# Softplus of the step size computed on quarter-width tiles and spread by matmul; last three modulation rows packed into one PSUM bank by column tiles

A Trainium2 kernel in raw Bass, reviewed for correctness before it was run.

## The reference

~~~python
import numpy as np
import jax
import jax.numpy as jnp
def _softmax(x, axis=-1):
    return jax.nn.softmax(x, axis=axis)
def _gelu(x):
    return jax.nn.gelu(x, approximate=True)
def _silu(x):
    return jax.nn.silu(x)
def _sigmoid(x):
    return jax.nn.sigmoid(x)
def _layernorm(x, axis=-1, eps=1e-05):
    m = jnp.mean(x, axis=axis, keepdims=True)
    v = jnp.var(x, axis=axis, keepdims=True)
    return (x - m) / jnp.sqrt(v + eps)
def _scatter_add(tgt, idx, src, axis=0):
    return tgt.at[idx].add(src)
def _segment_sum(src, seg, n):
    return jax.ops.segment_sum(src, seg, n)
kernel_name = 'mk_adaln_d1_jaxref_r4_3e8f2e'
def setup_inputs(seed: int=0):
    np.random.seed(seed)
    _w = jnp.asarray
    def _L0_attn_setup():
        import jax, jax.numpy as jnp
        import numpy as np
        from jax import lax
        def _causal_depthwise_conv(x, conv_w, conv_b):
            K = conv_w.shape[-1]
            xc = jnp.transpose(x, (0, 2, 1))
            xc = jnp.pad(xc, ((0, 0), (0, 0), (K - 1, 0)))
            D = xc.shape[1]
            y = lax.conv_general_dilated(xc, conv_w, window_strides=(1,), padding='VALID', dimension_numbers=('NCH', 'OIH', 'NCH'), feature_group_count=D)
            y = y + conv_b[None, :, None]
            return jnp.transpose(y, (0, 2, 1))
        key = jax.random.key(seed)
        ks = jax.random.split(key, 7)
        B, L, Dm, S, K = (4, 1024, 512, 128, 4)
        s = 0.02
        x = jax.random.normal(ks[0], (B, L, Dm), dtype=jnp.float32)
        Wxproj = jax.random.normal(ks[1], (2 * S + 1, Dm), dtype=jnp.float32) * s
        Winproj = jax.random.normal(ks[2], (S, Dm), dtype=jnp.float32) * s
        Woutproj = jax.random.normal(ks[3], (Dm, S), dtype=jnp.float32) * s
        conv_w = jax.random.normal(ks[4], (Dm, 1, K), dtype=jnp.float32) * 0.5
        conv_b = jax.random.normal(ks[5], (Dm,), dtype=jnp.float32) * 0.02
        A_log = jnp.log(jnp.arange(1, S + 1, dtype=jnp.float32))
        D = jnp.ones((Dm,), dtype=jnp.float32)
        return {'x': x, 'Wxproj': Wxproj, 'Winproj': Winproj, 'Woutproj': Woutproj, 'conv_w': conv_w, 'conv_b': conv_b, 'A_log': A_log, 'D': D}
    _L0_attn_in = _L0_attn_setup()
    def _L0_ffn_setup():
        import jax, jax.numpy as jnp
        import numpy as np
        DIM = 512
        HIDDEN = 2048
        NUM_EXPERTS = 2
        BATCH, SEQ = (4, 256)
        key = jax.random.key(seed)
        k1, k2, k3, k4 = jax.random.split(key, 4)
        x = jax.random.normal(k1, (BATCH, SEQ, DIM), dtype=jnp.float32)
        w_router = jax.random.normal(k2, (NUM_EXPERTS, DIM), dtype=jnp.float32) * (1.0 / np.sqrt(DIM))
        w_fc = jax.random.normal(k3, (NUM_EXPERTS, HIDDEN, DIM), dtype=jnp.float32) * (1.0 / np.sqrt(DIM))
        w_proj = jax.random.normal(k4, (NUM_EXPERTS, DIM, HIDDEN), dtype=jnp.float32) * (1.0 / np.sqrt(HIDDEN))
        return {'x': x, 'w_router': w_router, 'w_fc': w_fc, 'w_proj': w_proj}
    _L0_ffn_in = _L0_ffn_setup()
    _L0_c = _w((lambda *s: np.random.randn(*s).astype(np.float32) * 0.05)(4, 512))
    _L0_wmod = _w((lambda *s: np.random.randn(*s).astype(np.float32) * 0.05)(512, 6 * 512) * 512 ** (-0.5))
    _d = {'L0_attn_x': _L0_attn_in['x'], 'L0_attn_Wxproj': _L0_attn_in['Wxproj'], 'L0_attn_Winproj': _L0_attn_in['Winproj'], 'L0_attn_Woutproj': _L0_attn_in['Woutproj'], 'L0_attn_conv_w': _L0_attn_in['conv_w'], 'L0_attn_conv_b': _L0_attn_in['conv_b'], 'L0_attn_A_log': _L0_attn_in['A_log'], 'L0_attn_D': _L0_attn_in['D'], 'L0_ffn_w_router': _L0_ffn_in['w_router'], 'L0_ffn_w_fc': _L0_ffn_in['w_fc'], 'L0_ffn_w_proj': _L0_ffn_in['w_proj'], 'L0_c': _L0_c, 'L0_wmod': _L0_wmod}
    _x0 = _d['L0_attn_x']
    _d['L0_attn_x'] = jax.random.normal(jax.random.fold_in(jax.random.key(seed), 1), (4, 512, 512), dtype=_x0.dtype)
    del _x0
    return _d
def reference(L0_attn_x, L0_attn_Wxproj, L0_attn_Winproj, L0_attn_Woutproj, L0_attn_conv_w, L0_attn_conv_b, L0_attn_A_log, L0_attn_D, L0_ffn_w_router, L0_ffn_w_fc, L0_ffn_w_proj, L0_c, L0_wmod):
    def _L0_attn_ref(x, Wxproj, Winproj, Woutproj, conv_w, conv_b, A_log, D):
        import jax, jax.numpy as jnp
        import numpy as np
        from jax import lax
        def _causal_depthwise_conv(x, conv_w, conv_b):
            K = conv_w.shape[-1]
            xc = jnp.transpose(x, (0, 2, 1))
            xc = jnp.pad(xc, ((0, 0), (0, 0), (K - 1, 0)))
            D = xc.shape[1]
            y = lax.conv_general_dilated(xc, conv_w, window_strides=(1,), padding='VALID', dimension_numbers=('NCH', 'OIH', 'NCH'), feature_group_count=D)
            y = y + conv_b[None, :, None]
            return jnp.transpose(y, (0, 2, 1))
        S = A_log.shape[0]
        x_conv = _causal_depthwise_conv(x, conv_w, conv_b)
        ssm_params = jnp.einsum('bld,pd->blp', x, Wxproj)
        Bmat = ssm_params[..., :S]
        Cmat = ssm_params[..., S:2 * S]
        delta = jax.nn.softplus(ssm_params[..., 2 * S:])
        A = -jnp.exp(A_log)
        deltaA = jnp.exp(A[None, None, :] * delta)
        x_state = jnp.einsum('bld,sd->bls', x_conv, Winproj)
        Bu = delta * Bmat * x_state
        def combine(c1, c2):
            a1, b1 = c1
            a2, b2 = c2
            return (a1 * a2, a2 * b1 + b2)
        _, h = lax.associative_scan(combine, (deltaA, Bu), axis=1)
        h_mod = Cmat * h
        out = jnp.einsum('bls,ds->bld', h_mod, Woutproj) + D[None, None, :] * x_conv
        return out
    def _L0_ffn_ref(x, w_router, w_fc, w_proj):
        import jax, jax.numpy as jnp
        import numpy as np
        DIM = 512
        HIDDEN = 2048
        NUM_EXPERTS = 2
        BATCH, SEQ = (4, 256)
        bsz, seq, dim = x.shape
        num_experts = w_router.shape[0]
        x_flat = x.reshape(-1, dim)
        logits = x_flat @ w_router.T
        probs = jax.nn.softmax(logits, axis=-1)
        top_idx = jnp.argmax(probs, axis=-1)
        top_weight = jnp.take_along_axis(probs, top_idx[:, None], axis=1)[:, 0]
        h = jnp.einsum('nd,ehd->enh', x_flat, w_fc)
        a = jnp.square(jnp.where(h >= 0, h, 0.5 * h))
        expert_out = jnp.einsum('enh,edh->end', a, w_proj)
        mask = (top_idx[None, :] == jnp.arange(num_experts)[:, None]).astype(x.dtype)
        out = jnp.einsum('end,en->nd', expert_out, mask * top_weight[None, :])
        return out.reshape(bsz, seq, dim)
    x = L0_attn_x
    mod = (_silu(L0_c) @ L0_wmod).reshape(L0_c.shape[0], 6, 1, -1)
    sa, ca, ga, sb, cb, gb = (mod[:, 0], mod[:, 1], mod[:, 2], mod[:, 3], mod[:, 4], mod[:, 5])
    ga = (2 * (ga >= 0) - 1) * jnp.maximum(jnp.abs(ga), 0.25)
    gb = (2 * (gb >= 0) - 1) * jnp.maximum(jnp.abs(gb), 0.25)
    h = _layernorm(x, axis=-1) * (1 + ca) + sa
    x = x + ga * _L0_attn_ref(h, L0_attn_Wxproj, L0_attn_Winproj, L0_attn_Woutproj, L0_attn_conv_w, L0_attn_conv_b, L0_attn_A_log, L0_attn_D)
    h = _layernorm(x, axis=-1) * (1 + cb) + sb
    x = x + gb * _L0_ffn_ref(h, L0_ffn_w_router, L0_ffn_w_fc, L0_ffn_w_proj)
    return x
_drawn_inputs = setup_inputs
def setup_inputs(seed=0):
    import zlib
    import numpy as np
    out = dict(_drawn_inputs(seed))
    spreads = {'L0_attn_D': (1.0, 0.6)}
    factors = {'L0_attn_Wxproj': 8.0,
     'L0_attn_Winproj': 8.0,
     'L0_attn_Woutproj': 7.459,
     'L0_attn_conv_b': 8.0,
     'L0_attn_A_log': 8.0,
     'L0_ffn_w_router': 8.0,
     'L0_ffn_w_fc': 8.0,
     'L0_ffn_w_proj': 8.0}
    for name, (base, spread) in spreads.items():
        noise = np.random.default_rng([zlib.crc32(name.encode()), seed]).standard_normal(out[name].shape)
        drawn = base * np.exp(spread * noise) if base else spread * noise
        out[name] = jnp.asarray(drawn.astype(out[name].dtype))
    for name, factor in factors.items():
        out[name] = (out[name] * factor).astype(out[name].dtype)
    return out
~~~

## The kernel before

This version passed the check below.

Parts that the change does not touch are left out, as marked.

~~~python
import concourse.bass as bass
from concourse import mybir
import numpy as np
from contextlib import ExitStack
F32 = mybir.dt.float32
F32R = mybir.dt.float32r
I32 = mybir.dt.int32
U32 = mybir.dt.uint32
ALU = mybir.AluOpType
ACT = mybir.ActivationFunctionType
P = 128
NB = 4
L = 512
DM = 512
S = 128
TAPS = 4
PAD = TAPS - 1
HID = 2048
NE = 2
TOK = NB * L
KT = DM // P
TJ = L // P
UNITS = (4, 4, 4, 3, 2)
NU = len(UNITS)
FIRST = (0, 4, 8, 12, 15)
NSUB = sum(UNITS)
WIDE = max(UNITS)
ROWS = NSUB * P
HB = 256
NHB = HID // HB
HM = HB // P
CH = 8
META = 4
XRING = 3
EPS = 1e-5
NO_TOKEN = 2 * TOK - 1
LEFT = 2 * WIDE
# ... lines 38 to 49 left out
NOUT = len(assigned(0))
CHANGES = sum(a != b for k in range(LEFT) for a, b in zip(assigned(k), assigned(k + 1)))
class Steps:
    def __init__(self, eng, sem):
        self.eng, self.sem, self.n = eng, sem, 0
    def mark(self, ins):
        ins.then_inc(self.sem, 1)
        self.n += 1
        return self.n
# ... lines 59 to 67 left out
def build(nc, x, cT, wmod, wx, win, wout, conv_w, conv_b, A_log, Dvec, router_rows, wffn, out):
    with ExitStack() as ctx:
# ... lines 70 to 72 left out
        def sem(name):
            return ctx.enter_context(nc.semaphore(name))
        def psum(name):
            return ctx.enter_context(nc.psum_tensor(name, [P, 512], F32))
        CHB = CH * 512 * 4
# ... lines 78 to 80 left out
        XSB = KT * ROWS * 4
        o_acc = o_xs + 2 * XSB
        AB = HM * WIDE * P * 4
# ... lines 84 to 96 left out
        DIRECT = FIRST[2]
        SLOT = DM * 4
        RAW_SLOTS, HALF = CHB // SLOT, CHB // SLOT // 2
# ... lines 100 to 108 left out
        ZB = TJ * DM * 4
# ... lines 110 to 114 left out
        limit = [o_const]
        def take(name, shape, dt=F32):
            o = cur[0]
            cur[0] += (int(np.prod(shape[1:])) * 4 + 31) // 32 * 32
# ... lines 119 to 122 left out
        def x_row(b, j):
            return x_in[:, b, j, :] if b < XRING else x3[:, j, :]
        eabs = take("eabs", [P, L])
        Bu = junk = eabs
        w1 = take("w1", [P, L])
        dA = w1
        lw = take("lw", [P, L])
        delta = lw
        hs = take("hs", [P, L])
        hT = [take("hT0", [P, KT, L + PAD]), at("hT1", [P, KT, L + PAD], F32, o_wlo)]
        perm = take("perm", [P, TJ, P])
        xc = take("xc", [P, 2, KT, L])
        diag = take("diag", [P, 2, KT, P])
        wx_sb = take("wx_sb", [P, KT, 2 * S + 1])
# ... lines 137 to 146 left out
        wout_sb = const("wout_sb", [P, DM])
        ident = const("ident", [P, P])
        before = const("before", [P, P])
        ones = const("ones", [P, P])
        colidx = const("colidx", [P, P])
        gap = const("gap", [P, META])
        wdb = const("wdb", [P, KT, P])
        c_sb = const("c_sb", [P, KT * NB])
        sc = const("sc", [P, KT * NB])
        sct = const("sct", [P, KT * NB])
        cw = const("cw", [P, KT, TAPS])
        cb = const("cb", [P, KT])
        Dv = const("Dv", [P, KT])
# ... lines 160 to 225 left out
        GATES = (*range(DIRECT, NSUB - 2), *range(DIRECT))
# ... lines 227 to 234 left out
        ga_dram = nc.dram_tensor("ga_rows", [NB, DM], F32, kind="Internal").ap()
        gb_dram = nc.dram_tensor("gb_rows", [NB, DM], F32, kind="Internal").ap()
        scal_dram = nc.dram_tensor("router_sums", [NB * 2], F32, kind="Internal").ap()
        wd_dram = nc.dram_tensor("router_rows_scaled", [NB, DM], F32, kind="Internal").ap()
        meta_dram = nc.dram_tensor("sorted_rows", [ROWS, META], F32, kind="Internal").ap()
# ... lines 240 to 261 left out
        s_const = sem("pool_consts")
        s_dconst = sem("dve_consts")
        s_sil = sem("silu_exp_done")
        s_silu = sem("silu_ready")
        s_cols = sem("mod_columns_ready")
        s_mm = sem("mod_row_done")
        s_wdb = sem("delta_weights_ready")
        s_Dga = sem("D_ga_ready")
        s_diag = sem("diagonals_ready")
        s_wg = sem("out_weights_ready")
        s_rw = [sem(f"mod_row_ready{r}") for r in range(6)]
        s_mc = sem("mod_row_turned")
        s_gar = sem("ga_row_ready")
# ... lines 275 to 293 left out
        s_pb = sem("B_C_products_done")
        s_px = sem("state_product_done")
        s_ab = sem("abs_ready")
        s_u = sem("exp_minus_abs_ready")
        s_w1 = sem("one_plus_u_ready")
        s_lw = sem("log_ready")
        s_dl = sem("delta_ready")
        s_dA = sem("decay_ready")
        s_bu = sem("Bu_ready")
        s_hm = sem("state_ready")
        s_y = sem("mixer_output_done")
        s_x2 = sem("x2_ready")
        s_ve2 = sem("expert_stats_ready")
# ... lines 307 to 345 left out
        s_yu = sem("y_used")
        s_or = sem("out_row_ready")
        NBLK = NB * TJ
        FROM_BACK = ROWS - P
        out_bank = (pO[0], pO[1], pX, pB)
        ORDER = (1, 2, 3, 0)
        row_bank = (pO[0], pX, pO[0], pT[0], pT[1], pO[1])
        col_bank = (pO[1], pO[1], pO[1], pT[0], pT[1])
        place_bank = [(pT[0], pT[1], pT[0], pT[1])] * (NB - 1) + [(pD, pX, pO[0], pO[1])]
        block = ctx.enter_context(nc.Block())
        @block.sync
        def _(sp):
            def load_wmod(n, row):
                sp.dma_start(wm[n][:, :, :], wmod[row]).then_inc(s_wm[n], 16)
            def load_x(b):
                sp.dma_start(x_in[:, b] if b < XRING else x3[:, :, :], x[b]).then_inc(s_x[b], 16)
            sp.dma_start(c_sb[:, :], cT).then_inc(s_c, 16)
            load_wmod(0, 1)
# ... lines 364 to 367 left out
            for dst, src in ((wx_sb[:, :, :], wx), (win_sb[:, :, :], win), (wout_sb[:, :], wout)):
                sp.dma_start(dst, src).then_inc(s_wt, 16)
            sp.dma_start(router[:, :, :], router_rows.partition_broadcast(NB)).then_inc(s_wr, 16)
            load_wmod(2, 2)
# ... lines 372 to 379 left out
            for b in range(NB):
                sp.dma_start(ga_bc[:, b, :], ga_dram[b].partition_broadcast(P)).then_inc(s_gbc, 16)
            sp.wait_ge(s_mm, 4)
            load_x(3)
            sp.wait_ge(s_wdr, 1)
# ... lines 385 to 553 left out
        def _(act):
            def guess1(b):
                act.wait_ge(s_zz, b + 1)
                act.activation(lnv[:, :], ve[:, :], ACT.Ln).then_inc(s_l0, 1)
                act.wait_ge(s_l0, b + 1)
                act.activation(r0[:, :], lnv[:, :], ACT.Exp, scale=-0.5).then_inc(s_r0, 1)
            def mod_row_copy(r):
                act.wait_ge(s_mm, r + 1)
                if r in (2, 3):
                    act.wait_ge(s_mc, r - 1)
                if r == 4:
                    act.wait_ge(s_gar, 1)
                if r == 5:
                    act.wait_ge(s_mc, 4)
                    act.wait_ge(s_wdr, 1)
                act.activation(mod_row[r % 2][:, :], row_bank[r][0:NB, :], ACT.Identity,
                               bias=1.0 if r in (0, 3) else 0.0).then_inc(s_rw[r], 1)
            def normalize1(b):
                act.wait_ge(s_rs, b + 1)
                if b >= 2:
                    act.wait_ge(s_mm, b - 1)
                for j in range(TJ):
                    act.activation(z[b][:, j, :], x_row(b, j), ACT.Identity, bias=nm[:, j:j + 1],
                                   scale=rs[:, j:j + 1]).then_inc(s_z, 1)
            def modulate1(b, ks):
                if ks[0] == 0:
                    wait(act, s_cv, KT * (b - 1))
                    wait(act, s_pb, 2 * (b - 1))
                for k in ks:
                    act.wait_ge(s_zT, KT * b + k + 1)
                    act.activation(hT[b % 2][:, k, PAD:PAD + L], pT[k % 2][:, :], ACT.Identity,
                                   bias=cols[:, 0, k, b:b + 1], scale=cols[:, 1, k, b:b + 1]).then_inc(s_hT, 1)
            def last_tap(b, ks):
                if ks[0] == 0:
                    wait(act, s_y, TJ * (b - 1))
                for k in ks:
                    act.wait_ge(s_hT, KT * b + k + 1)
                    act.activation(xc[:, b % 2, k, :], hT[b % 2][:, k, PAD:PAD + L], ACT.Identity,
                                   bias=cb[:, k:k + 1], scale=cw[:, k, PAD:TAPS]).then_inc(s_y0, 1)
            def exp_minus_abs(b):
                act.wait_ge(s_pd, b + 1)
                wait(act, s_hm, b)
                wait(act, s_q, TJ * (b - 1))
                act.activation(eabs[:, :], pD[:, :], ACT.Abs).then_inc(s_ab, 1)
                act.wait_ge(s_ab, b + 1)
                act.activation(eabs[:, :], eabs[:, :], ACT.Exp, scale=-1.0).then_inc(s_u, 1)
            def log_part(b):
                act.wait_ge(s_w1, 2 * b + 2)
                act.activation(lw[:, :], w1[:, :], ACT.Ln).then_inc(s_lw, 1)
            def decay(b):
                act.wait_ge(s_dl, b + 1)
                act.activation(dA[:, :], delta[:, :], ACT.Exp, scale=Acol[:, 0:1]).then_inc(s_dA, 1)
            def guess2(b):
                act.wait_ge(s_ve2, b + 1)
                act.activation(lnv2[:, :], ve2[:, :], ACT.Ln).then_inc(s_l2, 1)
                act.wait_ge(s_l2, b + 1)
                act.activation(r02[:, :], lnv2[:, :], ACT.Exp, scale=-0.5).then_inc(s_r2, 1)
            def normalize2(b):
                act.wait_ge(s_rs2, b + 1)
# ... lines 613 to 615 left out
                for j in range(TJ):
                    act.activation(z2[:, j, :], res[:, b % 2, j, :], ACT.Identity, bias=nm2[:, j:j + 1],
                                   scale=rs2[:, j:j + 1]).then_inc(s_z2, 1)
            def margin_exp(b):
                act.wait_ge(s_al, b + 1)
                act.activation(eal[:, :], al[:, :], ACT.Exp, scale=-1.0).then_inc(s_ea, 1)
            def diagonals(b):
                wait(act, s_y, TJ * (b - 1))
                for k in range(KT):
                    act.activation(diag[:, b % 2, k, :], ident[:, :], ACT.Identity, scale=Dga[:, k, b:b + 1]).then_inc(s_diag, 1)
            def split_first(cs):
                act.wait_ge(s_mm, 6)
                for c in cs:
                    act.wait_ge(s_raw[c // 4], 16)
                    act.activation(Whi[:, 0, c, :], raw[:, c, :], ACT.Copy).then_inc(s_whi, 1)
            def place(b, js=range(TJ)):
                act.wait_ge(s_off, b + 1)
                if b == 0 and 0 in js:
                    act.wait_ge(s_wg, NB)
                    act.wait_ge(s_mm, 5)
                    act.wait_ge(s_cols, 4)
                    act.wait_ge(s_wds, 16)
                    act.wait_ge(s_sms, 2)
                for j in js:
# ... lines 640 to 645 left out
                    for k in range(KT):
                        act.activation(XSfull[:, k, bass.ds(first, P)], place_bank[b][j][:, P * k:P * k + P], ACT.Identity,
                                       bias=cols[:, 4, k, b:b + 1], scale=cols[:, 3, k, b:b + 1]).then_inc(s_e0, 1)
                    if b < NB - 1:
                        act.wait_ge(s_e0, KT * (n + 1))
                        act.activation(XSfull[:, :, bass.ds(first + (FROM_BACK - P * n), P)],
                                       XSfull[:, :, bass.ds(first, P)], ACT.Copy).then_inc(s_e1, 1)
            act.preload_act_table_set("natural_log_exp_and_others")
            act.wait_ge(s_c, 16)
            act.activation(sc[:, :], c_sb[:, :], ACT.Exp, scale=-1.0).then_inc(s_sil, 1)
            mod_row_copy(0)
            guess1(0)
            act.wait_ge(s_small, 64)
            act.activation(Acol[:, :], Al[:, :], ACT.Exp).then_inc(s_A, 1)
            normalize1(0)
            act.wait_ge(s_cols, 2)
            act.wait_ge(s_dconst, 1)
            modulate1(0, (0, 1))
# ... lines 664 to 674 left out
            last_tap(1, (0, 1))
            act.wait_ge(s_const, 9)
            act.wait_ge(s_Dga, 1)
            diagonals(0)
            modulate1(1, (2, 3))
            last_tap(1, (2, 3))
            guess1(2)
            exp_minus_abs(1)
            diagonals(1)
            log_part(1)
            normalize1(2)
            mod_row_copy(3)
            mod_row_copy(4)
            decay(1)
            guess2(0)
            modulate1(2, (0, 1))
            guess1(3)
            modulate1(2, (2, 3))
            last_tap(2, range(KT))
            normalize2(0)
            margin_exp(0)
            normalize1(3)
            exp_minus_abs(2)
            diagonals(2)
            place(0, (0,))
            log_part(2)
            place(0, (1,))
            modulate1(3, (0, 1))
            place(0, (2, 3))
            decay(2)
            modulate1(3, (2, 3))
            guess2(1)
            last_tap(3, range(KT))
            normalize2(1)
            margin_exp(1)
            exp_minus_abs(3)
            diagonals(3)
            place(1, (0,))
            log_part(3)
            place(1, (1, 2, 3))
            decay(3)
            mod_row_copy(5)
            guess2(2)
            normalize2(2)
            margin_exp(2)
            split_first(range(4))
            place(2, (0, 1))
            guess2(3)
            place(2, (2, 3))
            def high_rows(u):
                start_row = act.value_load(startI[0:1, u:u + 1], min_val=0, max_val=ROWS - P * UNITS[u])
                for k in range(KT):
                    act.activation(XShi[:, k, bass.ds(start_row, P * UNITS[u])], XSfull[:, k, bass.ds(start_row, P * UNITS[u])],
                                   ACT.Copy).then_inc(s_xhi, 1)
            act.wait_ge(s_early, 2)
            act.wait_ge(s_e0, KT * TJ * (NB - 1))
# ... lines 731 to 735 left out
            place(NB - 1, (0, 1))
            act.wait_ge(s_x2, TJ * NB)
            split_first(range(4, CH))
            def job(par, hb, u, between=()):
# ... lines 740 to 746 left out
                for m in range(HM):
# ... lines 748 to 750 left out
                    else:
                        wait(act, s_yy, NSUB * hb + FIRST[u])
                    act.activation(ahi[:, m, 0:w], twice_h[:, m, 0:w], ACT.Square, scale=0.5).then_inc(s_ah[m], 1)
                    act.activation(a_full[:, m, 0:w], twice_h[:, m, 0:w], ACT.Square, scale=0.5).then_inc(s_af[m], 1)
            def last_job():
# ... lines 756 to 762 left out
                for m in range(HM):
                    act.wait_ge(s_q2[m], i + 1)
                    act.activation(ahi_last[:, m, :], twice_h[:, m, 0:w], ACT.Square, scale=0.5).then_inc(s_ah[m], 1)
                    act.activation(full_last[:, m, :], twice_h[:, m, 0:w], ACT.Square, scale=0.5).then_inc(s_af[m], 1)
            def split_half(par, hb, i):
                act.wait_ge(s_raw[i], 16 * (hb + 1))
                for c in range(4 * i, 4 * i + 4):
                    act.activation(Whi[:, 1 - par, c, :], raw[:, c, :], ACT.Copy).then_inc(s_whi, 1)
            for u in range(NU):
                if u == 0:
# ... lines 773 to 795 left out
        @block.tensor
        def _(pe):
            def mod_rows(r):
                pe.wait_ge(s_wm[r], 16)
                if r == 2:
                    pe.wait_ge(s_rw[0], 1)
                if r in (3, 4):
                    pe.wait_ge(s_hT, KT * 2)
                if r == 5:
                    pe.wait_ge(s_x2, TJ * 2 + 1)
                for k in range(KT):
                    mm = pe.matmul(row_bank[r][0:NB, :], sc[:, NB * k:NB * k + NB], wm[r][:, k, :],
                                   start=(k == 0), stop=(k == KT - 1))
                mm.then_inc(s_mm, 1)
            def turn(r):
                if r == 2:
                    pe.wait_ge(s_gar, 1)
                else:
                    pe.wait_ge(s_rw[r], 1)
                if r < 3:
                    wait(pe, s_cols, r)
                for k in range(KT):
                    o = KT * NB * (r % 3) + NB * k
                    row = gate_row if r == 2 else mod_row[r % 2]
                    mm = pe.transpose(col_bank[r][:, o:o + NB], row[:, P * k:P * k + P], ident[0:NB, 0:NB])
                mm.then_inc(s_mc, 1)
            def transposes1(b, ks=range(KT)):
                for k in ks:
                    wait(pe, s_e0, KT * (TJ * (b - 3) + k + 1))
                    if b == 2 and k < 2:
                        pe.wait_ge(s_cols, 3 + k)
                    wait(pe, s_hT, KT * b + k - 1)
                    for j in range(TJ):
                        if k == 0:
                            pe.wait_ge(s_z, TJ * b + j + 1)
                        mm = pe.transpose(pT[k % 2][:, P * j:P * j + P], z[b][:, j, P * k:P * k + P], ident[:, :])
                    mm.then_inc(s_zT, 1)
            def delta_product(b):
                wait(pe, s_dl, b)
                for k in range(KT):
                    pe.wait_ge(s_hT, KT * b + k + 1)
                    mm = pe.matmul(pD[:, :], wdb[:, k, :], hT[b % 2][:, k, PAD:PAD + L], start=(k == 0), stop=(k == KT - 1))
                mm.then_inc(s_pd, 1)
            def C_product(b):
                wait(pe, s_hm, b)
                for k in range(KT):
                    mm = pe.matmul(pC[:, :], wx_sb[:, k, S:2 * S], hT[b % 2][:, k, PAD:PAD + L],
                                   start=(k == 0), stop=(k == KT - 1))
                mm.then_inc(s_pb, 1)
            def B_product(b):
                wait(pe, s_x2, TJ * (b - 1) + ORDER.index(3) + 1)
                for k in range(KT):
                    mm = pe.matmul(pB[:, :], wx_sb[:, k, 0:S], hT[b % 2][:, k, PAD:PAD + L],
                                   start=(k == 0), stop=(k == KT - 1))
                mm.then_inc(s_pb, 1)
            def state_product(b):
                if b == 0:
                    pe.wait_ge(s_rw[1], 1)
                for k in range(KT):
                    pe.wait_ge(s_cv, KT * b + k + 1)
                    mm = pe.matmul(pX[:, :], win_sb[:, k, :], xc[:, b % 2, k, :], start=(k == 0), stop=(k == KT - 1))
                mm.then_inc(s_px, 1)
            def skip_product(b, j):
                if j == 0:
                    wait(pe, s_rk, b)
                    if b == 0:
                        pe.wait_ge(s_rw[2], 1)
                if j == 1:
                    wait(pe, s_x2, TJ * b)
                    if b == NB - 1:
                        pe.wait_ge(s_rw[5], 1)
                if j >= 2:
                    pe.wait_ge(s_bu, b + 1)
                pe.wait_ge(s_diag, KT * (b + 1))
                for m in range(KT):
                    pe.matmul(out_bank[j][:, P * m:P * m + P], xc[:, b % 2, m, P * j:P * j + P], diag[:, b % 2, m, :],
                              start=(m == 0), stop=False)
            def state_output(b, j):
                pe.matmul(out_bank[j][:, :], hs[:, P * j:P * j + P], woutg[b][:, :], start=False, stop=True).then_inc(s_y, 1)
            def prefix(b):
                pe.wait_ge(s_m1, b + 1)
                pe.wait_ge(s_x2, TJ * (b + 1))
                pe.matmul(pO[0][:, 0:TJ], before[:, :], m1[:, :], start=True, stop=True).then_inc(s_pf, 1)
                pe.matmul(pO[0][:, TJ:2 * TJ], ones[:, :], m1[:, :], start=True, stop=True).then_inc(s_pf, 1)
            def permuted_block(b, j):
                n = TJ * b + j
                if j < 2:
                    pe.wait_ge(s_hT, min(KT * (b + 2) + j + 3, KT * NB))
                else:
                    pe.wait_ge(s_hT, min(KT * (b + 3) + j - 1, KT * NB))
                if b < NB - 1:
                    wait(pe, s_e0, KT * (n - 1))
                else:
                    pe.wait_ge(s_rk, NB)
                    pe.wait_ge(s_x2, TJ * NB)
                pe.wait_ge(s_pm, n + 1)
                pe.wait_ge(s_z2, n + 1)
                for k in range(KT):
                    mm = pe.transpose(place_bank[b][j][:, P * k:P * k + P], z2[:, j, P * k:P * k + P], perm[:, j, :])
                mm.then_inc(s_pz, 1)
            pe.wait_ge(s_const, 9)
            pe.wait_ge(s_dconst, 1)
# ... lines 898 to 900 left out
            mod_rows(0)
            mod_rows(1)
            turn(0)
            transposes1(0, (0, 1))
            turn(1)
            transposes1(0, (2, 3))
            pe.wait_ge(s_wdb, 1)
            delta_product(0)
            mod_rows(2)
            C_product(0)
            B_product(0)
            transposes1(1, (0, 1))
            turn(2)
            state_product(0)
            transposes1(1, (2, 3))
            for b in range(NB):
                nxt = b + 1 < NB
                for j in ORDER[:3]:
                    skip_product(b, j)
                if b == 0:
                    skip_product(b, 0)
                pe.wait_ge(s_hm, b + 1)
                pe.wait_ge(s_wg, b + 1)
                for j in ORDER[:3]:
# ... lines 925 to 930 left out
                state_output(b, 0)
                if not nxt:
                    permuted_block(b - 1, 2)
                    permuted_block(b - 1, 3)
                if b == 0:
                    delta_product(1)
                    mod_rows(3)
                    mod_rows(4)
                    turn(3)
                elif nxt:
                    permuted_block(b - 1, 0)
                    permuted_block(b - 1, 1)
                if nxt:
                    C_product(b + 1)
                if b == 0:
                    turn(4)
                if b == 1:
                    transposes1(b + 2, (0, 1))
                if nxt:
                    B_product(b + 1)
                if b == 0:
                    transposes1(b + 2, (0, 1))
                if b > 0 and nxt:
                    permuted_block(b - 1, 2)
                    permuted_block(b - 1, 3)
                if b == 2:
                    mod_rows(5)
                if nxt:
                    state_product(b + 1)
                if b + 2 < NB:
                    transposes1(b + 2, (2, 3))
                    delta_product(b + 2)
                prefix(b)
            PARTS = ((0, 0), (0, 1), (1, 0))
            W, XS, A = (Whi, Wlo), (XShi, XSlo), (ahi, alo)
            def first_fc(u, parts):
                def body(e):
                    for n in parts:
# ... lines 969 to 971 left out
                        for m in range(HM):
# ... lines 973 to 979 left out
                            if n == 2:
                                mm.then_inc(s_h[m], 1)
                with pe.If(pick[u] > 0):
                    body(1)
# ... lines 984 to 1092 left out
        def _(dve):
            own = Steps(dve, s_dve)
            def stats(rows, stt, mvt, vet, done):
# ... lines 1096 to 1102 left out
                own.settle()
                dve.tensor_scalar(vet[:, :], mvt[:, :, 1], EPS, None, ALU.add).then_inc(done, 1)
            def newton(vet, guess, tmp, rst, mvt, nmt, ready):
                own.link(dve.tensor_tensor(tmp[:, :], guess[:, :], guess[:, :], ALU.mult))
# ... lines 1107 to 1124 left out
            def conv(b, tap, ks, done):
                for k in ks:
# ... lines 1127 to 1132 left out
                    if tap < PAD - 1:
                        done[k] = own.mark(ins)
                    else:
                        ins.then_inc(s_cv, 1)
            def softplus_residue(b):
                dve.wait_ge(s_u, b + 1)
                dve.tensor_scalar(w1[:, :], eabs[:, :], 1.0, None, ALU.add).then_inc(s_w1, 1)
                dve.wait_ge(s_w1, 2 * b + 1)
                own.link(dve.scalar_tensor_tensor(eabs[:, :], w1[:, :], -1.0, eabs[:, :], ALU.add, ALU.subtract))
                dve.sem_inc(s_w1, 1)
            def softplus(b):
                dve.wait_ge(s_lw, b + 1)
                own.link(dve.tensor_tensor(lw[:, :], lw[:, :], eabs[:, :], ALU.subtract))
                dve.scalar_tensor_tensor(delta[:, :], pD[:, :], 0.0, lw[:, :], ALU.max, ALU.add).then_inc(s_dl, 1)
            def scan(b):
                dve.wait_ge(s_dl, b + 1)
                dve.wait_ge(s_pb, 2 * b + 2)
                own.link(dve.tensor_tensor(Bu[:, :], delta[:, :], pB[:, :], ALU.mult))
                dve.wait_ge(s_px, b + 1)
                dve.tensor_tensor(Bu[:, :], Bu[:, :], pX[:, :], ALU.mult).then_inc(s_bu, 1)
                dve.wait_ge(s_bu, b + 1)
                dve.wait_ge(s_dA, b + 1)
                wait(dve, s_y, TJ * b)
                own.link(dve.tensor_tensor_scan(hs[:, :], dA[:, :], Bu[:, :], 0.0, ALU.mult, ALU.add))
                dve.tensor_tensor(hs[:, :], hs[:, :], pC[:, :], ALU.mult).then_inc(s_hm, 1)
            def residual(b, n):
                j = ORDER[n]
                dve.wait_ge(s_y, TJ * b + n + 1)
                if n == 0:
                    if b >= 2:
                        dve.wait_ge(s_x2o[b - 2], 16)
                dve.tensor_tensor(res[:, b % 2, j, :], out_bank[j][:, :], x_row(b, j), ALU.add).then_inc(s_x2, 1)
            def row_stats2(b, n):
                j = ORDER[n]
                dve.wait_ge(s_x2, TJ * b + n + 1)
                if n == 0:
                    wait(dve, s_rs2, b)
# ... lines 1170 to 1177 left out
            def margin_products(b):
                if b == 0:
                    dve.wait_ge(s_bc, 16 * NB)
                for j in range(TJ):
                    dve.wait_ge(s_x2, TJ * (b + 1))
                    wait(dve, s_q, TJ * b + j)
                    dve.tensor_tensor_reduce(junk[:, :] if b < NB - 1 else xc[:, 0, 0, :], res[:, b % 2, j, :], bc[:, b, :], 1.0, 0.0, ALU.mult, ALU.add,
                                             q[:, j:j + 1]).then_inc(s_q, 1)
            def margins(b):
# ... lines 1187 to 1195 left out
                wait(dve, s_cand, b)
                dve.tensor_scalar(m1[:, :], lg[:, :], 0.0, None, ALU.is_gt).then_inc(s_m1, 1)
                dve.scalar_tensor_tensor(al[:, :], lg[:, :], -1.0, lg[:, :], ALU.mult, ALU.max).then_inc(s_al, 1)
            def ranks(b):
                dve.wait_ge(s_pf, 2 * b + 2)
# ... lines 1201 to 1205 left out
                wait(dve, s_e0, KT * TJ * (b - 1))
                dve.tensor_tensor(offI[:, b % 2, :], blkF[:, TJ * b:TJ * b + TJ], excl[:, :], ALU.subtract).then_inc(s_off, 1)
                wait(dve, s_pos, b)
                dve.tensor_tensor(rank[:, :], excl[:, :], pO[0][:, 0:TJ], ALU.add).then_inc(s_rk, 1)
            def permutations(b):
                wait(dve, s_pz, TJ * b)
                for j in range(TJ):
                    dve.tensor_scalar(perm[:, j, :], colidx[:, :], place_col[:, j:j + 1], None, ALU.is_equal).then_inc(s_pm, 1)
            def top_weight(b):
                dve.wait_ge(s_ea, b + 1)
                own.link(dve.tensor_scalar(den[:, :], eal[:, :], 1.0, None, ALU.add))
                dve.wait_ge(s_pad, 1)
                wait(dve, s_sc2[b % 2], 16 * TJ * (b // 2))
                dve.reciprocal(meta[:, b % 2, :, 0:1], den[:, :].rearrange("p (j o) -> p j o", o=1)).then_inc(s_tw, 1)
            def mod_columns(r, n):
                o = KT * NB * (r % 3)
                dve.wait_ge(s_mc, r + 1)
                dve.tensor_copy(cols[:, n, :, :].rearrange("p k b -> p (k b)"), col_bank[r][:, o:o + KT * NB]).then_inc(s_cols, 1)
            def assign_first():
                dve.wait_ge(s_vec, 3 * 2 + 2 + NOUT)
                own.link(dve.tensor_scalar(front[:, :], least[:, :], run[:, 0:1], None, ALU.is_ge))
                dve.tensor_scalar(pickI[:, 0:2], front[:, :], -2.0, 2.0, ALU.mult, ALU.add).then_inc(s_early, 1)
                own.mark(dve.tensor_tensor(startf[:, :], front[:, :], reach[:, :], ALU.mult))
# ... lines 1229 to 1251 left out
            def router_row(first):
                dve.wait_ge(s_dif, 1)
                if first:
                    dve.wait_ge(s_rw[3], 1)
                    dve.tensor_tensor_reduce(wd_row[:, :], mod_row[1][:, :], router[:, 0, :], 1.0, 0.0, ALU.mult, ALU.add,
                                             sums[:, 0:1]).then_inc(s_sms, 1)
                    dve.wait_ge(s_sms, 1)
                    dve.sem_inc(s_wdr, 1)
                else:
                    dve.wait_ge(s_rw[4], 1)
                    dve.tensor_tensor_reduce(cb1[:, :], mod_row[0][:, :], router[:, 0, :], 1.0, 0.0, ALU.mult, ALU.add,
                                             sums[:, 1:2]).then_inc(s_sms, 1)
# ... lines 1264 to 1266 left out
            def lows(cs):
                for c in cs:
                    dve.wait_ge(s_whi, c + 1)
                    dve.tensor_tensor(Wlo[:, 0, c, :], raw[:, c, :], Whi[:, 0, c, :].bitcast(F32), ALU.subtract).then_inc(s_wlo, 1)
            own.mark(dve.memset(ones[:, :], 1.0))
            own.mark(dve.memset(run[:, :], 0.0))
            own.mark(dve.memset(hT[0][:, :, 0:PAD], 0.0))
            own.mark(dve.memset(eabs[:, :], 0.5))
            dve.memset(hT[1][:, :, 0:PAD], 0.0).then_inc(s_dconst, 1)
            dve.wait_ge(s_sil, 1)
            own.link(dve.tensor_scalar(sct[:, :], sc[:, :], 1.0, None, ALU.add))
            own.link(dve.reciprocal(sct[:, :], sct[:, :]))
            dve.tensor_tensor(sc[:, :], c_sb[:, :], sct[:, :], ALU.mult).then_inc(s_silu, 1)
            dve.wait_ge(s_const, 9)
            own.mark(dve.tensor_copy(tokF[:, :], tokbat[:, :, 0]))
# ... lines 1282 to 1286 left out
            newton1(0)
            dve.wait_ge(s_mm, 2)
            dve.tensor_copy(mod_row[1][:, :], row_bank[1][0:NB, :]).then_inc(s_rw[1], 1)
            mod_columns(0, 1)
            mod_columns(1, 0)
            dve.wait_ge(s_A, 1)
            dve.tensor_scalar(Acol[:, :], Acol[:, :], -1.0, None, ALU.mult).then_inc(s_An, 1)
            dve.wait_ge(s_wt, 48)
            for k in range(KT):
                ins = dve.tensor_scalar(wdb[:, k, :], ones[:, :], wx_sb[:, k, 2 * S:2 * S + 1], None, ALU.mult)
                if k < KT - 1:
                    own.mark(ins)
                else:
                    ins.then_inc(s_wdb, 1)
            taps = {}
            conv(0, 0, (0, 1), taps)
            row_stats1(1, (0, 1))
            conv(0, 0, (2, 3), taps)
            softplus_residue(0)
            stats1(1, (2, 3))
            dve.wait_ge(s_rw[2], 1)
            dve.wait_ge(s_dif, 1)
            clamp(mod_row[0][:, :], gate_row[:, :], router[:, 1, :], s_gar)
# ... lines 1310 to 1312 left out
            conv(0, 2, range(KT), taps)
            dve.wait_ge(s_mc, 3)
            dve.tensor_tensor(Dga[:, :, :], col_bank[2][:, 2 * KT * NB:3 * KT * NB].rearrange("p (k b) -> p k b", b=NB),
                              Dv[:, :].unsqueeze(2).broadcast_to([P, KT, NB]), ALU.mult).then_inc(s_Dga, 1)
            for b in range(NB):
                nxt = b + 1 < NB
# ... lines 1319 to 1345 left out
                    else:
                        row_stats2(b, n)
                if nxt:
                    conv(b + 1, 2, (2, 3), taps)
                    if b == 0:
                        router_row(True)
                    softplus(b + 1)
                    for n in range(TJ):
                        row_stats2(b, n)
                stats2(b)
                if b == 0:
                    mod_columns(3, 3)
                    mod_columns(4, 4)
                    router_row(False)
                    stats1(3)
                margin_products(b)
                if b == 0:
                    newton1(3)
                newton2(b)
                margins(b)
            def low_rows(u):
                start_row = dve.value_load(startI[0:1, u:u + 1], min_val=0, max_val=ROWS - P * UNITS[u])
                for k in range(KT):
                    dve.wait_ge(s_xhi, KT * u + k + 1)
                    dve.tensor_tensor(XSlo[:, k, bass.ds(start_row, P * UNITS[u])], XSfull[:, k, bass.ds(start_row, P * UNITS[u])],
                                      XShi[:, k, bass.ds(start_row, P * UNITS[u])].bitcast(F32), ALU.subtract).then_inc(s_xlo, 1)
            def place_from_back(j):
                b = NB - 1
# ... lines 1374 to 1385 left out
            def low(hb, u):
                i, w = NU * hb + u, P * UNITS[u]
                for m in range(HM):
                    dve.wait_ge(s_af[m], i + 1)
                    dve.tensor_tensor(alo[:, m, 0:w], a_full[:, m, 0:w], ahi[:, m, 0:w].bitcast(F32),
                                      ALU.subtract).then_inc(s_al2[m], 1)
            def accumulate(mode, hb, u):
                for s in range(UNITS[u]):
# ... lines 1394 to 1499 left out
def kernel(**inputs):
# ... lines 1501 to 1523 left out
    args = [nc.dram_tensor(k, v.shape, mybir.dt.from_np(v.dtype), kind="ExternalInput").ap() for k, v in arrays.items()]
    out = nc.dram_tensor("out", (TOK, DM), F32, kind="ExternalOutput").ap()
# ... lines 1526 to 1529 left out
~~~

## The change

Delta is one number per token, so the version stops computing its softplus replicated over 128 partitions of 512 columns. Four column-tiled matmuls put the four 128-token blocks on the four 32-partition quadrants of `pD[:, 0:P]`, the softplus chain runs on a [128, 128] tile `sp`, and `spread_delta` broadcasts the result back to [128, 512] with one-hot stationary columns. Modulation rows 3, 4 and 5 are computed together in separate quadrants of `pT[0]`, which brings row 5 forward. The instruction orders on ScalarE, VectorE and TensorE are rearranged around the shorter chain.

~~~diff
--- before.py
+++ after.py
@@ -19,8 +19,9 @@
 NE = 2
 TOK = NB * L
 KT = DM // P
 TJ = L // P
+QUARTER = P // TJ
 UNITS = (4, 4, 4, 3, 2)
 NU = len(UNITS)
 FIRST = (0, 4, 8, 12, 15)
 NSUB = sum(UNITS)
@@ -125,10 +126,9 @@
         eabs = take("eabs", [P, L])
         Bu = junk = eabs
         w1 = take("w1", [P, L])
         dA = w1
-        lw = take("lw", [P, L])
-        delta = lw
+        delta = take("delta", [P, L])
         hs = take("hs", [P, L])
         hT = [take("hT0", [P, KT, L + PAD]), at("hT1", [P, KT, L + PAD], F32, o_wlo)]
         perm = take("perm", [P, TJ, P])
         xc = take("xc", [P, 2, KT, L])
@@ -149,9 +149,9 @@
         before = const("before", [P, P])
         ones = const("ones", [P, P])
         colidx = const("colidx", [P, P])
         gap = const("gap", [P, META])
-        wdb = const("wdb", [P, KT, P])
+        sp = const("sp", [P, P])
         c_sb = const("c_sb", [P, KT * NB])
         sc = const("sc", [P, KT * NB])
         sct = const("sct", [P, KT * NB])
         cw = const("cw", [P, KT, TAPS])
@@ -264,9 +264,8 @@
         s_sil = sem("silu_exp_done")
         s_silu = sem("silu_ready")
         s_cols = sem("mod_columns_ready")
         s_mm = sem("mod_row_done")
-        s_wdb = sem("delta_weights_ready")
         s_Dga = sem("D_ga_ready")
         s_diag = sem("diagonals_ready")
         s_wg = sem("out_weights_ready")
         s_rw = [sem(f"mod_row_ready{r}") for r in range(6)]
@@ -296,8 +295,10 @@
         s_ab = sem("abs_ready")
         s_u = sem("exp_minus_abs_ready")
         s_w1 = sem("one_plus_u_ready")
         s_lw = sem("log_ready")
+        s_sp = sem("softplus_ready")
+        s_sd = sem("delta_spread_done")
         s_dl = sem("delta_ready")
         s_dA = sem("decay_ready")
         s_bu = sem("Bu_ready")
         s_hm = sem("state_ready")
@@ -348,10 +349,11 @@
         NBLK = NB * TJ
         FROM_BACK = ROWS - P
         out_bank = (pO[0], pO[1], pX, pB)
         ORDER = (1, 2, 3, 0)
-        row_bank = (pO[0], pX, pO[0], pT[0], pT[1], pO[1])
-        col_bank = (pO[1], pO[1], pO[1], pT[0], pT[1])
+        row_bank = (pO[0], pX, pO[0], pT[0], pT[0], pT[0])
+        row_tile = (0, 0, 0, 0, 32, 64)
+        col_bank = (pO[1], pO[1], pO[1], pT[1], pT[1])
         place_bank = [(pT[0], pT[1], pT[0], pT[1])] * (NB - 1) + [(pD, pX, pO[0], pO[1])]
         block = ctx.enter_context(nc.Block())
         @block.sync
         def _(sp):
@@ -565,9 +567,9 @@
                     act.wait_ge(s_gar, 1)
                 if r == 5:
                     act.wait_ge(s_mc, 4)
                     act.wait_ge(s_wdr, 1)
-                act.activation(mod_row[r % 2][:, :], row_bank[r][0:NB, :], ACT.Identity,
+                act.activation(mod_row[r % 2][:, :], row_bank[r][row_tile[r]:row_tile[r] + NB, :], ACT.Identity,
                                bias=1.0 if r in (0, 3) else 0.0).then_inc(s_rw[r], 1)
             def normalize1(b):
                 act.wait_ge(s_rs, b + 1)
                 if b >= 2:
@@ -593,15 +595,19 @@
             def exp_minus_abs(b):
                 act.wait_ge(s_pd, b + 1)
                 wait(act, s_hm, b)
                 wait(act, s_q, TJ * (b - 1))
-                act.activation(eabs[:, :], pD[:, :], ACT.Abs).then_inc(s_ab, 1)
+                act.activation(eabs[:, 0:P], pD[:, 0:P], ACT.Abs).then_inc(s_ab, 1)
                 act.wait_ge(s_ab, b + 1)
-                act.activation(eabs[:, :], eabs[:, :], ACT.Exp, scale=-1.0).then_inc(s_u, 1)
+                act.activation(eabs[:, 0:P], eabs[:, 0:P], ACT.Exp, scale=-1.0).then_inc(s_u, 1)
             def log_part(b):
                 act.wait_ge(s_w1, 2 * b + 2)
-                act.activation(lw[:, :], w1[:, :], ACT.Ln).then_inc(s_lw, 1)
+                wait(act, s_sd, b)
+                act.activation(sp[:, :], w1[:, 0:P], ACT.Ln).then_inc(s_lw, 1)
             def decay(b):
+                act.wait_ge(s_sd, b + 1)
+                wait(act, s_bu, b)
+                act.activation(delta[:, :], pD[:, :], ACT.Copy).then_inc(s_dl, 1)
                 act.wait_ge(s_dl, b + 1)
                 act.activation(dA[:, :], delta[:, :], ACT.Exp, scale=Acol[:, 0:1]).then_inc(s_dA, 1)
             def guess2(b):
                 act.wait_ge(s_ve2, b + 1)
@@ -677,15 +683,16 @@
             act.wait_ge(s_Dga, 1)
             diagonals(0)
             modulate1(1, (2, 3))
             last_tap(1, (2, 3))
+            exp_minus_abs(1)
             guess1(2)
-            exp_minus_abs(1)
             diagonals(1)
             log_part(1)
-            normalize1(2)
             mod_row_copy(3)
             mod_row_copy(4)
+            normalize1(2)
+            mod_row_copy(5)
             decay(1)
             guess2(0)
             modulate1(2, (0, 1))
             guess1(3)
@@ -699,23 +706,24 @@
             place(0, (0,))
             log_part(2)
             place(0, (1,))
             modulate1(3, (0, 1))
-            place(0, (2, 3))
+            place(0, (2,))
+            guess2(1)
+            place(0, (3,))
             decay(2)
             modulate1(3, (2, 3))
-            guess2(1)
             last_tap(3, range(KT))
             normalize2(1)
             margin_exp(1)
             exp_minus_abs(3)
             diagonals(3)
             place(1, (0,))
             log_part(3)
-            place(1, (1, 2, 3))
+            place(1, (1, 2))
+            guess2(2)
+            place(1, (3,))
             decay(3)
-            mod_row_copy(5)
-            guess2(2)
             normalize2(2)
             margin_exp(2)
             split_first(range(4))
             place(2, (0, 1))
@@ -798,16 +806,22 @@
             def mod_rows(r):
                 pe.wait_ge(s_wm[r], 16)
                 if r == 2:
                     pe.wait_ge(s_rw[0], 1)
-                if r in (3, 4):
-                    pe.wait_ge(s_hT, KT * 2)
-                if r == 5:
-                    pe.wait_ge(s_x2, TJ * 2 + 1)
                 for k in range(KT):
                     mm = pe.matmul(row_bank[r][0:NB, :], sc[:, NB * k:NB * k + NB], wm[r][:, k, :],
                                    start=(k == 0), stop=(k == KT - 1))
                 mm.then_inc(s_mm, 1)
+            def last_mod_rows():
+                for r in (3, 4, 5):
+                    pe.wait_ge(s_wm[r], 16)
+                pe.wait_ge(s_hT, KT * 2)
+                for k in range(KT):
+                    for r in (3, 4, 5):
+                        mm = pe.matmul(row_bank[r][row_tile[r]:row_tile[r] + NB, :], sc[:, NB * k:NB * k + NB], wm[r][:, k, :],
+                                       start=(k == 0), stop=(k == KT - 1), tile_position=(0, row_tile[r]))
+                        if k == KT - 1:
+                            mm.then_inc(s_mm, 1)
             def turn(r):
                 if r == 2:
                     pe.wait_ge(s_gar, 1)
                 else:
@@ -821,10 +835,12 @@
                 mm.then_inc(s_mc, 1)
             def transposes1(b, ks=range(KT)):
                 for k in ks:
                     wait(pe, s_e0, KT * (TJ * (b - 3) + k + 1))
-                    if b == 2 and k < 2:
-                        pe.wait_ge(s_cols, 3 + k)
+                    if b == 2 and k == 0:
+                        pe.wait_ge(s_rw[5], 1)
+                    if b == 2 and k == 1:
+                        pe.wait_ge(s_cols, 4)
                     wait(pe, s_hT, KT * b + k - 1)
                     for j in range(TJ):
                         if k == 0:
                             pe.wait_ge(s_z, TJ * b + j + 1)
@@ -833,10 +849,18 @@
             def delta_product(b):
                 wait(pe, s_dl, b)
                 for k in range(KT):
                     pe.wait_ge(s_hT, KT * b + k + 1)
-                    mm = pe.matmul(pD[:, :], wdb[:, k, :], hT[b % 2][:, k, PAD:PAD + L], start=(k == 0), stop=(k == KT - 1))
+                    for j in range(TJ):
+                        o = QUARTER * j
+                        mm = pe.matmul(pD[o:o + QUARTER, 0:P], wx_sb[:, k, 2 * S:2 * S + 1].broadcast_to([P, QUARTER]), hT[b % 2][:, k, PAD + P * j:PAD + P * j + P],
+                                       start=(k == 0), stop=(k == KT - 1), tile_position=(0, o))
                 mm.then_inc(s_pd, 1)
+            def spread_delta(b):
+                pe.wait_ge(s_sp, b + 1)
+                for j in range(TJ):
+                    mm = pe.matmul(pD[:, P * j:P * j + P], ident[:, QUARTER * j:QUARTER * j + 1].broadcast_to([P, P]), sp[:, :], start=True, stop=True)
+                mm.then_inc(s_sd, 1)
             def C_product(b):
                 wait(pe, s_hm, b)
                 for k in range(KT):
                     mm = pe.matmul(pC[:, :], wx_sb[:, k, S:2 * S], hT[b % 2][:, k, PAD:PAD + L],
@@ -861,10 +885,8 @@
                     if b == 0:
                         pe.wait_ge(s_rw[2], 1)
                 if j == 1:
                     wait(pe, s_x2, TJ * b)
-                    if b == NB - 1:
-                        pe.wait_ge(s_rw[5], 1)
                 if j >= 2:
                     pe.wait_ge(s_bu, b + 1)
                 pe.wait_ge(s_diag, KT * (b + 1))
                 for m in range(KT):
@@ -903,20 +925,23 @@
             turn(0)
             transposes1(0, (0, 1))
             turn(1)
             transposes1(0, (2, 3))
-            pe.wait_ge(s_wdb, 1)
+            pe.wait_ge(s_wt, 48)
             delta_product(0)
             mod_rows(2)
             C_product(0)
             B_product(0)
             transposes1(1, (0, 1))
             turn(2)
+            spread_delta(0)
             state_product(0)
             transposes1(1, (2, 3))
             for b in range(NB):
                 nxt = b + 1 < NB
-                for j in ORDER[:3]:
+                for n, j in enumerate(ORDER[:3]):
+                    if n == 2 and b == 2:
+                        delta_product(3)
                     skip_product(b, j)
                 if b == 0:
                     skip_product(b, 0)
                 pe.wait_ge(s_hm, b + 1)
@@ -933,17 +958,16 @@
                     permuted_block(b - 1, 2)
                     permuted_block(b - 1, 3)
                 if b == 0:
                     delta_product(1)
-                    mod_rows(3)
-                    mod_rows(4)
-                    turn(3)
+                    last_mod_rows()
                 elif nxt:
                     permuted_block(b - 1, 0)
                     permuted_block(b - 1, 1)
                 if nxt:
                     C_product(b + 1)
                 if b == 0:
+                    turn(3)
                     turn(4)
                 if b == 1:
                     transposes1(b + 2, (0, 1))
                 if nxt:
@@ -952,15 +976,15 @@
                     transposes1(b + 2, (0, 1))
                 if b > 0 and nxt:
                     permuted_block(b - 1, 2)
                     permuted_block(b - 1, 3)
-                if b == 2:
-                    mod_rows(5)
                 if nxt:
                     state_product(b + 1)
+                    spread_delta(b + 1)
                 if b + 2 < NB:
                     transposes1(b + 2, (2, 3))
-                    delta_product(b + 2)
+                if b == 0:
+                    delta_product(2)
                 prefix(b)
             PARTS = ((0, 0), (0, 1), (1, 0))
             W, XS, A = (Whi, Wlo), (XShi, XSlo), (ahi, alo)
             def first_fc(u, parts):
@@ -1135,16 +1159,16 @@
                     else:
                         ins.then_inc(s_cv, 1)
             def softplus_residue(b):
                 dve.wait_ge(s_u, b + 1)
-                dve.tensor_scalar(w1[:, :], eabs[:, :], 1.0, None, ALU.add).then_inc(s_w1, 1)
+                dve.tensor_scalar(w1[:, 0:P], eabs[:, 0:P], 1.0, None, ALU.add).then_inc(s_w1, 1)
                 dve.wait_ge(s_w1, 2 * b + 1)
-                own.link(dve.scalar_tensor_tensor(eabs[:, :], w1[:, :], -1.0, eabs[:, :], ALU.add, ALU.subtract))
+                own.link(dve.scalar_tensor_tensor(eabs[:, 0:P], w1[:, 0:P], -1.0, eabs[:, 0:P], ALU.add, ALU.subtract))
                 dve.sem_inc(s_w1, 1)
             def softplus(b):
                 dve.wait_ge(s_lw, b + 1)
-                own.link(dve.tensor_tensor(lw[:, :], lw[:, :], eabs[:, :], ALU.subtract))
-                dve.scalar_tensor_tensor(delta[:, :], pD[:, :], 0.0, lw[:, :], ALU.max, ALU.add).then_inc(s_dl, 1)
+                own.link(dve.tensor_tensor(sp[:, :], sp[:, :], eabs[:, 0:P], ALU.subtract))
+                dve.scalar_tensor_tensor(sp[:, :], pD[:, 0:P], 0.0, sp[:, :], ALU.max, ALU.add).then_inc(s_sp, 1)
             def scan(b):
                 dve.wait_ge(s_dl, b + 1)
                 dve.wait_ge(s_pb, 2 * b + 2)
                 own.link(dve.tensor_tensor(Bu[:, :], delta[:, :], pB[:, :], ALU.mult))
@@ -1218,9 +1242,9 @@
                 wait(dve, s_sc2[b % 2], 16 * TJ * (b // 2))
                 dve.reciprocal(meta[:, b % 2, :, 0:1], den[:, :].rearrange("p (j o) -> p j o", o=1)).then_inc(s_tw, 1)
             def mod_columns(r, n):
                 o = KT * NB * (r % 3)
-                dve.wait_ge(s_mc, r + 1)
+                dve.wait_ge(s_mc, r + 1 if r < 3 else 5)
                 dve.tensor_copy(cols[:, n, :, :].rearrange("p k b -> p (k b)"), col_bank[r][:, o:o + KT * NB]).then_inc(s_cols, 1)
             def assign_first():
                 dve.wait_ge(s_vec, 3 * 2 + 2 + NOUT)
                 own.link(dve.tensor_scalar(front[:, :], least[:, :], run[:, 0:1], None, ALU.is_ge))
@@ -1290,15 +1314,8 @@
             mod_columns(0, 1)
             mod_columns(1, 0)
             dve.wait_ge(s_A, 1)
             dve.tensor_scalar(Acol[:, :], Acol[:, :], -1.0, None, ALU.mult).then_inc(s_An, 1)
-            dve.wait_ge(s_wt, 48)
-            for k in range(KT):
-                ins = dve.tensor_scalar(wdb[:, k, :], ones[:, :], wx_sb[:, k, 2 * S:2 * S + 1], None, ALU.mult)
-                if k < KT - 1:
-                    own.mark(ins)
-                else:
-                    ins.then_inc(s_wdb, 1)
             taps = {}
             conv(0, 0, (0, 1), taps)
             row_stats1(1, (0, 1))
             conv(0, 0, (2, 3), taps)
@@ -1348,15 +1365,15 @@
                 if nxt:
                     conv(b + 1, 2, (2, 3), taps)
                     if b == 0:
                         router_row(True)
+                        mod_columns(3, 3)
+                        mod_columns(4, 4)
                     softplus(b + 1)
                     for n in range(TJ):
                         row_stats2(b, n)
                 stats2(b)
                 if b == 0:
-                    mod_columns(3, 3)
-                    mod_columns(4, 4)
                     router_row(False)
                     stats1(3)
                 margin_products(b)
                 if b == 0:
~~~

## The check

The check is the build for the chip, then a run in the instruction-level simulator with its race detector on. The run must end, and the outputs must be finite and agree with the reference within bounds. The ways it can end:

A. it passes
B. a data race: two accesses to the same memory (SBUF, PSUM or DRAM) that nothing orders, a PSUM bank conflict among them
C. a semaphore race: a wait that different increments can meet, or an increment or clear that is not ordered with a wait and can change what the wait sees
D. deadlock or hang: instructions wait on each other for ever, whether the build finds the cycle, the simulator stops, or the run times out
E. NaN or inf turns up in an output or on the way
F. wrong values: finite, but they differ from the reference by more than the check allows
G. a read of memory that was never written or still holds another tile's data, or an access out of bounds
H. the build refuses the kernel: no space, an operand or instruction that the hardware rules do not allow, or a check of the builder such as low-precision accumulation
I. the chip stops the program with an error

## The review, before the run

**`pD`.** For each batch the order is as follows.
- `delta_product` waits `s_dl >= b`, which is ScalarE's Copy of the previous batch.
- Abs waits `s_pd`. VectorE's read in `softplus` follows through `s_u`, `s_w1` and `s_lw`.
- `spread_delta` waits `s_sp`, and the Copy in `decay` waits `s_sd`.

No two engines hold the bank unordered. `permuted_block(3, 0)` reuses it after `s_x2 >= 16`, which implies scan(3) and so `s_dl >= 4`.

**`sp`, `delta`, `w1`/`dA`, `eabs`.**
- Ln into `sp` waits `wait(act, s_sd, b)`, so the previous spread has read it.
- The Copy into `delta` waits `s_bu >= b`. That increment follows the linked `delta * pB`, and `s_hm` covers the old Exp.
- `dA` overwrites `w1` after `s_sd`, so after the residue and Ln.
- `eabs` keeps its `s_hm` and `s_q` waits.
- `sp` is written on all 128 partitions before PE reads it, so zero times garbage cannot occur.

**Indices and numerics.**
- Quadrant j holds tokens 128j to 128j+127. Column 32j of `ident` selects row 32j into `pD[:, 128j:128j+128]`, which is correct.
- The formula is unchanged, and the spread multiplies by 1 and adds zeros.

**Accumulation bits.** `delta_product` and `last_mod_rows` interleave open groups in one bank, each in its own 32-partition quadrant. The Trainium skill's PSUM page says `first_mm` clears only the bank times the quadrants written, so the groups are independent. The four spread matmuls each start and stop; clearing bits leaves earlier data intact.

**Counts.** `s_sp`, `s_sd` and `s_dl` each rise once per batch from a single engine. `s_mm` still reaches 4, 5, 6 in row order. `mod_columns` waits `s_mc` 5 for both late rows because they now share `pT[1]`.

**Deadlock trace.**
- Batch 0 to 1: PE runs delta(1), rows 3–5, C(1), turns 3 and 4, B(1), transposes1(2, 0–1), state(1), spread(1).
- ScalarE runs copies 3 and 4, normalize1(2), copy 5, decay(1). Copy 5 needs `s_mc` 4 and `s_wdr`, and neither depends on decay.
- Transposes k=0,1 of batch 2 need only `s_hT` 7 and 8. k=2 comes after spread(1), so modulate1(2) may follow decay(1).
- Batch 2: transposes1(3, 3) needs `s_e0` 16; `place(0, (3,))` precedes `decay(2)`.
- delta(3) needs `s_dl` 3 and `s_hT` 16, both available by then. C(3), which has no `s_hT` wait of its own, still follows it.
- `exp_minus_abs(1)` before `guess1(2)` is safe only if newton1(2) follows scan(0) on VectorE. Old `guess1(2)` already stood behind diagonals(0) and modulate1(1), which makes that the natural order.
- The earlier `guess2(1)` and `guess2(2)` need log_part and earlier PE work.

**Bank reuse.** `last_mod_rows` waits `s_hT` 8, so `pT[0]` and `pT[1]` are drained. Batch-2 transposes wait `s_rw[5]` for `pT[0]` and `s_cols` 4 for `pT[1]`. `mod_row[1]` is protected by `s_mc` 4 and `s_wdr`. Dropping the `s_rw[5]` wait on `pO[1]` is right, because row 5 left that bank.

**Removed `wdb`.** PE now waits `s_wt` 48 itself, which covers `wx_sb` and `win_sb`. The closure `sp` is shadowed only inside the sync block, where the parameter is intended.

**Least trust.** ScalarE copies row 3 at `s_mm` 4 while PE may still be writing rows 4 and 5 to the same bank `pT[0]`. They lie in quadrants 0, 1 and 2. The skill's PSUM page reports different quadrants of one bank running clean; a checker that works by whole bank would object.

Three smaller doubts remain.
- `last_mod_rows` needs `s_wm[5]` before `s_mm` 4, so the unseen load of row 5 must not wait for that.
- The unseen `decay(0)` must follow normalize1(1) and mod_row_copy(2) on ScalarE.
- The builder must accept fp32 column tiles at 96 and zero-step stationary operands. The skill's TensorE page allows column position 96.

Chances: A 76, B 9, C 1, D 5, E 1, F 3, G 1, H 4, I 0.

Forecast: A.

## The result

The version passed the check. It also gave the right result on a Trainium2 chip.

## Why

The pass rests on a handful of orders that the change had to get right together.

**Three row groups in one bank.** `last_mod_rows` opens rows 3, 4 and 5 in `pT[0]` with `k` outer and `r` inner, so three accumulation groups are open at once. `row_tile = (0, 0, 0, 0, 32, 64)` gives each its own 32-partition quadrant. The Trainium skill's page "PSUM — Partial Sum Buffer" says a first matmul clears the written bits of the bank for the quadrants it writes. Starts 0, 4 and 8 would have put all three in one quadrant, where that page does not count groups on different partitions as independent (not run); 4 and 8 are also not column-tile positions. `delta_product` is safe in the same way at 0, 32, 64 and 96.

ScalarE may copy row 3 once `s_mm` is 4, while PE finishes rows 4 and 5 in other quadrants of that bank. The same page reports this kind of overlap as clean. The check raised no conflict, and the chip gave the right result.

**Turned rows in one bank.** `turn(3)` and `turn(4)` both write `pT[1]`, in different columns of all partitions. VectorE therefore waits `r + 1 if r < 3 else 5`. With the old `r + 1`, `mod_columns(3, 3)` could have read the bank during `turn(4)`, which is a bank conflict (not run).

**Position of row 5's copy.** On PE in trip 0, `transposes1(2, (0, 1))` comes before `spread_delta(1)`, and at `k == 0` it waits `s_rw[5] >= 1`. On ScalarE, `mod_row_copy(5)` comes before `decay(1)`, which waits `s_sd >= 2`. Had the copy stayed in its old place after `decay(3)`, ScalarE would have stopped in `decay(1)` waiting for the spread. PE would have stopped before the spread waiting for the copy (not run). The copy's own waits, `s_mm` 6, `s_mc` 4 and `s_wdr` 1, need nothing that lies after `decay(1)`.

**Position of the spread.** `spread_delta(1)` stands before `transposes1(2, (2, 3))`, whose `k = 2` needs `s_hT >= 9`. That count comes from `modulate1(2, (0, 1))`, which follows `decay(1)` on ScalarE. With the spread after those transposes the two engines would again have waited for each other (not run).

**Reuse of `pD`, `sp` and `delta`.**
- Abs and VectorE's `max` read raw `pD` before `s_sp`, and the spread waits for `s_sp`.
- The Copy in `decay` reads the spread result after `s_sd`, and the next `delta_product` waits `s_dl >= b`.
- `wait(act, s_sd, b)` keeps Ln from overwriting `sp` while PE reads it.
- `wait(act, s_bu, b)` keeps the Copy from overwriting `delta` while VectorE still multiplies by it.

**`hT` with `delta_product(3)` moved.** `modulate1` guards the reuse of `hT` against PE's products by `s_pb`. Each delta product still precedes the C product of its batch on PE, so that count still covers it.

**No unwritten operand.** The stationary operand is broadcast to `QUARTER` = 32 columns, so every partition of `pD[:, 0:P]` and then of `sp` holds a real value. With one column per block, 31 partitions of each quadrant would be unwritten. The softplus chain reads all 128 partitions, and the spread contracts over all of them (not run).

**Not settled by the printed lines.** Among these are VectorE's order between `newton1(2)` and `scan(0)`, the place of `decay(0)`, and the load of `wm[5]`. The pass shows they work, but the lines that order them are left out.

## On a chip

A simulator pass leaves open whether a ScalarE read of one quadrant of `pT[0]` beside PE writes to two others is clean in hardware. The Trainium skill's page "PSUM — Partial Sum Buffer" reports such pairs clean, and this version also gave the right result on a Trainium2 chip. A right result on a chip does not cover every timing.

## The review in hindsight

The forecast was right. The deciding steps were the quadrant argument for the interleaved groups and the observation that `spread_delta(1)` precedes the `k = 2` transposes. The place of least trust was also well chosen, and the check raised no objection there.

Two steps were weaker than they read. The deadlock trace says "Transposes k=0,1 of batch 2 need only `s_hT` 7 and 8." They also wait for `s_rw[5]`, `s_cols` 4 and the batch's `s_z`. The `s_rw[5]` wait stands before `spread_delta(1)` on PE, so it is the reason `mod_row_copy(5)` must precede `decay(1)`. The review names that wait only under bank reuse. The facts it did list, that copy 5 comes before `decay(1)` and needs nothing from it, close the case.

The other is "which makes that the natural order" for `guess1(2)`. `diagonals(0)` waits for `s_Dga`, which VectorE raises just before its batch loop, so `newton1(2)`, which needs `guess1(2)`, cannot stand before that loop. But neither `diagonals(0)` nor `modulate1(1)` depends on `scan(0)`, so their position does not show that `newton1(2)` follows it. The stated proviso held in this kernel; the support offered for it was incomplete.

## What to carry to other kernels

When a change moves a producer into a shared PSUM bank, recheck every reader's wait. A count that was enough for separate banks may have to cover the last writer of the shared one. Groups that are open together in one bank need separate 32-partition quadrants if each uses a first matmul; disjoint partitions in one quadrant are not enough. When a step gains a round trip between engines, list for each in-order engine every wait in front of the new instruction, and check that none is met only by work behind the step that consumes its result.
